# A change to a kernel

A Trainium2 kernel in raw Bass. Each change is traced through the code before it is run; then its result is given, and at the end why.

## The inputs

From the reference program:

~~~python
kernel_name = 'mk_macaron_d2_jaxref_r8_c3f962'
~~~

The reference program's inputs, by name, type and shape:

~~~text
L0_attn_x: float32 [16, 256, 128]
L0_attn_norm1_w: float32 [128]
L0_attn_Wx: float32 [128, 128]
L0_attn_Wy: float32 [128, 128]
L0_attn_conv_w: float32 [4, 128]
L0_attn_conv_b: float32 [128]
L0_attn_Wi: float32 [128, 128]
L0_attn_Wa: float32 [128, 128]
L0_attn_lam: float32 [128]
L0_attn_Wo: float32 [128, 128]
L0_attn_norm2_w: float32 [128]
L0_attn_Wg: float32 [128, 512]
L0_attn_Wu: float32 [128, 512]
L0_attn_Wd: float32 [512, 128]
L0_ffn_weight_q: int8 [128, 128]
L0_ffn_weight_scale: float32 [128]
L0_ffn_bias: float32 [128]
L1_attn_Wq: float32 [128, 128]
L1_attn_bq: float32 [128]
L1_attn_Wk: float32 [128, 128]
L1_attn_bk: float32 [128]
L1_attn_Wv: float32 [128, 128]
L1_attn_bv: float32 [128]
L1_attn_Wg: float32 [128, 128]
L1_attn_bg: float32 [128]
L1_attn_Wo: float32 [128, 128]
L1_attn_bo: float32 [128]
L1_ffn_Wg_s: float32 [256, 128]
L1_ffn_Wu_s: float32 [256, 128]
L1_ffn_Wd_s: float32 [128, 256]
L1_ffn_Wg: float32 [8, 256, 128]
L1_ffn_Wu: float32 [8, 256, 128]
L1_ffn_Wd: float32 [8, 128, 256]
L1_ffn_Wr: float32 [8, 128]
L1_ffn_rb: float32 [8]
~~~

## The kernel

This version passes the check below. Parts that the changes do not touch are left out, as marked.

~~~python
from contextlib import ExitStack
import concourse.bass as bass
from concourse import mybir
ALU = mybir.AluOpType
ACT = mybir.ActivationFunctionType
AX = mybir.AxisListType
F32 = mybir.dt.float32
BF16 = mybir.dt.bfloat16
I32 = mybir.dt.int32
U8 = mybir.dt.uint8
P = 128
B, S, D = 16, 256, 128
TOKENS = B * S
GROUP = 512
TILES = GROUP // P
GROUPS = TOKENS // GROUP
PAIRS = GROUPS // 2
# ... lines 18 to 22 left out
E_ROUTED, E_ALL, INNER = 8, 9, 256
IJ = INNER // P
SHARED = E_ROUTED
TOP_K = 2
NT = TOP_K * TOKENS // P + E_ROUTED
REGION = TOKENS + P
# ... lines 29 to 34 stand in the diff
C_CONST = 8.0
N1W, CW0, CB, LAM, N2W, BQ, BK, BG = 0, 1, 5, 6, 7, 8, 9, 10
NCOLS = 11
# ... lines 38 to 44 stand in the diff
        def sb(name, shape, dt=F32):
            return ctx.enter_context(nc.sbuf_tensor(name, shape, dt))
        def sem(name):
# ... lines 48 to 63 stand in the diff
        etabf = sb("etabf", [P, NT])
        stab = sb("stab", [P, NT])
# ... lines 66 to 76 stand in the diff
        wq = sb("wq", [P, P], BF16)
        cols = sb("cols", [P, NCOLS])
# ... lines 79 to 86 left out
        consts = sb("consts", [P, NCONST])
        ident = consts[:, K_ID:K_ID + P]
# ... lines 89 to 91 left out
        region = consts[:, K_REGION:K_REGION + E_ROUTED]
# ... lines 93 to 101 left out
        def two(name, shape, dt=F32):
            return [sb(f"{name}{h}", shape, dt) for h in range(2)]
# ... lines 104 to 106 left out
        m2 = two("m2", [P, TILES])
        mean = two("mean", [P, TILES])
# ... lines 109 to 115 stand in the diff
        qinv = two("qinv", [P, TILES])
        qt = two("qt", [P, TILES, P])
        qi = two("qi", [P, TILES, P], BF16)
        qit = two("qit", [P, GROUP], BF16)
        r2 = two("r2", [P, TILES])
        tt = two("tt", [P, TILES, P])
# ... lines 122 to 128 left out
        h1 = two("h1", [P, TILES, P])
# ... lines 130 to 134 left out
        across = two("across", [P, SEQS, P])
        tseg = two("tseg", [P, GROUP])
        tseg2 = two("tseg2", [P, GROUP // 2])
        probs = two("probs", [P, TILES, E_ROUTED])
        gt = [bufA[h][:, 0:256].rearrange("p (t e j) -> p t e j", t=TILES, e=E_ROUTED) for h in range(2)]
        eq = [bufB[h][:, 0:256].rearrange("p (t e j) -> p t e j", t=TILES, e=E_ROUTED) for h in range(2)]
        rank = two("rank", [P, TILES, E_ROUTED])
        chosen = two("chosen", [P, TILES, E_ROUTED], BF16)
        slot = two("slot", [P, TILES, E_ROUTED])
# ... lines 144 to 153 stand in the diff
        thid = two("thid", [P, INNER])
        thidt = two("thidt", [P, IJ, P])
        bank = [ctx.enter_context(nc.psum_tensor(f"bank{i}", [P, GROUP], F32)) for i in range(8)]
        def pb(h, k):
            return bank[4 * h + k]
# ... lines 159 to 186 left out
        s_pred = sem("s_pred"); s_cross = sem("s_cross"); s_cc = sem("s_cc"); s_o = sem("s_o")
        s_oc = sem("s_oc"); s_op = sem("s_op"); s_xbo = sem("s_xbo"); s_dg = sem("s_dg")
# ... lines 189 to 211 stand in the diff
            return buf[:, :].rearrange("p (b s) -> p b s", b=SEQS)
        def n(i, h, ph=0):
            return 2 * i + (h + 1 + GROUPS * ph)
        def tile_mm(pe, ps, lhs, rhs, w=P):
            for t in range(TILES):
                m = pe.matmul(ps[:, t * w:(t + 1) * w], lhs[:, t * P:(t + 1) * P], rhs, start=True, stop=True)
# ... lines 218 to 224 stand in the diff
                for t in range(TILES):
                    m = dve.bn_stats(stats[h][:, t, :], xg(i, h)[:, t, :])
                m.then_inc(s_stats, 1)
            for h in range(2):
                dve.wait_ge(s_stats, n(i, h, ph))
                dve.tensor_tensor(msum[h][:, :], stats[h][:, :, 1], stats[h][:, :, 4], ALU.add)
                dve.tensor_tensor(mdif[h][:, :], stats[h][:, :, 1], stats[h][:, :, 4], ALU.subtract)
                dve.tensor_tensor(m2[h][:, :], stats[h][:, :, 2], stats[h][:, :, 5], ALU.add).then_inc(s_mom, 1)
            for h in range(2):
                dve.wait_ge(s_mom, n(i, h, ph))
                dve.tensor_scalar(mean[h][:, :], msum[h][:, :], 0.5, None, ALU.mult)
                dve.scalar_tensor_tensor(out=mdif[h][:, :], in0=mdif[h][:, :], scalar=0.25, in1=mdif[h][:, :],
                                         op0=ALU.mult, op1=ALU.mult).then_inc(s_mean, 1)
            for h in range(2):
                dve.wait_ge(s_mean, n(i, h, ph))
                dve.scalar_tensor_tensor(out=var[h][:, :], in0=m2[h][:, :], scalar=1.0 / D, in1=mdif[h][:, :],
                                         op0=ALU.mult, op1=ALU.add).then_inc(s_mv, 1)
# ... lines 242 to 248 stand in the diff
            for h in range(2):
                pool.wait_ge(s_mv, n(i, h, ph))
# ... lines 251 to 253 left out
        def xt_tensor(pe, i, ph, k):
            for h in range(2):
                pe.wait_ge(s_xn, n(i, h, ph))
                transposes(pe, pb(h, 0), xn[h], ident).then_inc(s_xtr, 1)
        def xt_scalar(act, i, k):
            for h in range(2):
                act.wait_ge(s_xtr, n(i, h, k))
                act.activation(xt[h][:, :], pb(h, 0)[:, :], ACT.Copy).then_inc(s_xt, 1)
        block = ctx.enter_context(nc.Block())
        def quant_vector(dve, i, p, ph):
# ... lines 264 to 270 stand in the diff
                dve.tensor_scalar(qs[h][:, :], amax[h][:, :], Q_EPS, 1.0 / 127.0, ALU.max, ALU.mult).then_inc(s_qs, 1)
            for h in range(2):
                dve.wait_ge(s_qs, n(i, h, p))
                dve.reciprocal(qinv[h][:, :], qs[h][:, :]).then_inc(s_qinv, 1)
# ... lines 275 to 281 stand in the diff
                dve.wait_ge(s_qmul, n(i, h, p))
                dve.tensor_scalar(qt[h][:, :, :], qt[h][:, :, :], MAGIC - 128.0, MAGIC + 127.0,
                                  ALU.max, ALU.min).then_inc(s_qclip, 1)
            for h in range(2):
                dve.wait_ge(s_qclip, n(i, h, p))
                dve.tensor_scalar(qi[h][:, :, :], qt[h][:, :, :], -MAGIC, None, ALU.add).then_inc(s_qi, 1)
# ... lines 288 to 295 left out
            for h in range(2):
                dve.wait_ge(s_qz, n(i, h, p))
                dve.tensor_tensor(xg(i, h), xg(i, h), qt[h][:, :, :], ALU.add).then_inc(s_x, 1)
        def quant_gpsimd(pool, i, p, ph):
            ln_gpsimd(pool, i, ph)
            for h in range(2):
                pool.wait_ge(s_xn, n(i, h, ph))
                pool.tensor_tensor(xg(i, h), xg(i, h), half_qb[:, :, :], ALU.add).then_inc(s_qxb, 1)
# ... lines 304 to 310 left out
        def quant_scalar(act, i, p):
            for h in range(2):
                act.wait_ge(s_qtr, n(i, h, p))
                act.activation(qit[h][:, :], pb(h, 0)[:, 0:GROUP // 2].bitcast(BF16), ACT.Copy).then_inc(s_qit, 1)
        def l0_vector(dve, i, ph):
            ln_vector(dve, i, ph)
            for h in range(2):
# ... lines 318 to 324 stand in the diff
                    dve.wait_ge(s_xp, n(i, h))
# ... lines 326 to 343 left out
            for h in range(2):
                dve.wait_ge(s_scan, n(i, h))
                dve.wait_ge(s_yb, n(i, h))
# ... lines 347 to 353 stand in the diff
                for t in range(TILES):
                    m = dve.tensor_scalar(tt[h][:, t, :], h1[h][:, t, :], r2[h][:, t:t + 1], None, ALU.mult)
# ... lines 356 to 366 left out
        def l0_gpsimd(pool, i, ph):
            ln_gpsimd(pool, i, ph)
            for h in range(2):
                pool.wait_ge(s_rstd, n(i, h, ph))
                pool.tensor_tensor(r2[h][:, :], rstd[h][:, :], rstd[h][:, :], ALU.mult).then_inc(s_r2a, 1)
                pool.wait_ge(s_r2a, n(i, h))
                pool.tensor_tensor(r2[h][:, :], r2[h][:, :], var[h][:, :], ALU.mult).then_inc(s_r2b, 1)
                pool.wait_ge(s_r2b, 2 * (2 * i) + (2 * h + 1))
                pool.tensor_tensor(r2[h][:, :], r2[h][:, :], rms_eps[:, :], ALU.add).then_inc(s_r2b, 1)
                pool.wait_ge(s_r2b, 2 * (2 * i) + (2 * h + 2))
                pool.tensor_tensor(r2[h][:, :], r2[h][:, :], neg_half[:, :], ALU.pow).then_inc(s_r2, 1)
# ... lines 378 to 385 left out
            for h in range(2):
# ... lines 387 to 389 left out
                pool.tensor_tensor(r2[h][:, :], ss[h][:, :], neg_half[:, :], ALU.pow).then_inc(s_s2, 1)
            for h in range(2):
                pool.wait_ge(s_h1, n(i, h))
                pool.tensor_tensor(xg(i, h), xg(i, h), h1[h][:, :, :], ALU.add).then_inc(s_xh, 1)
        def l0_tensor(pe, i):
            for h in range(2):
                pe.wait_ge(s_t, n(i, h))
                transposes(pe, pb(h, 0), tt[h], ident).then_inc(s_ttr, 1)
# ... lines 398 to 409 left out
            for h in range(2):
                pe.wait_ge(s_u, n(i, h))
                transposes(pe, pb(h, 3), tt[h], ident).then_inc(s_utr, 1)
# ... lines 413 to 429 left out
        def l0_scalar(act, i):
            for h in range(2):
                act.wait_ge(s_ttr, n(i, h))
                act.activation(xt[h][:, :], pb(h, 0)[:, :], ACT.Copy).then_inc(s_tx, 1)
# ... lines 434 to 457 left out
            for h in range(2):
                act.wait_ge(s_utr, n(i, h))
                act.activation(xt[h][:, :], pb(h, 3)[:, :], ACT.Copy).then_inc(s_ut, 1)
# ... lines 461 to 463 left out
                    act.activation(gate[h][:, j, :], pb(h, 2 * (j % 2))[:, :], ACT.Gelu_apprx_tanh).then_inc(s_gelu, 1)
# ... lines 465 to 470 stand in the diff
                                  ALU.add).then_inc(s_rlb, 1)
            for h in range(2):
                dve.wait_ge(s_pr, n(i, h, p))
                pj = probs[h][:, :, None, :].to_broadcast([P, TILES, E_ROUTED, E_ROUTED])
                pe_ = probs[h][:, :, :, None].to_broadcast([P, TILES, E_ROUTED, E_ROUTED])
                dve.tensor_tensor(gt[h][:, :, :, :], pj, pe_, ALU.is_gt)
                dve.tensor_tensor(eq[h][:, :, :, :], pj, pe_, ALU.is_equal).then_inc(s_cmp, 1)
            for h in range(2):
                dve.wait_ge(s_cmp, n(i, h, p))
                dve.tensor_tensor(eq[h][:, :, :, :], eq[h][:, :, :, :],
                                  lower[:, None, :, :].to_broadcast([P, TILES, E_ROUTED, E_ROUTED]),
# ... lines 482 to 485 left out
            for h in range(2):
                dve.wait_ge(s_cms, n(i, h, p))
# ... lines 488 to 496 stand in the diff
                dve.wait_ge(s_slot, 2 * i + (h + 1 + (GROUPS + 1) * p))
                pref = pb(h, 1)[:, 0:(TILES + 1) * E_ROUTED].rearrange("p (t e) -> p t e", e=E_ROUTED)
                dve.tensor_tensor(slot[h][:, :, :], pref[:, 0:TILES, :],
                                  carry[h][:, None, :].to_broadcast([P, TILES, E_ROUTED]), ALU.add)
# ... lines 501 to 511 stand in the diff
                dve.tensor_reduce(score[:, i, h, :], scoref[h][:, :, :, :].rearrange("p r t e -> p (r t) e"),
                                  AX.X, ALU.add).then_inc(s_idx, 1)
            for j in range(IJ):
                for h in range(2):
                    dve.wait_ge(s_silu, 2 * IJ * i + (2 * j + h + 1 + GROUPS * IJ * p))
                    dve.wait_ge(s_su, 2 * IJ * i + (2 * j + h + 1 + GROUPS * IJ * p))
# ... lines 518 to 522 left out
            for h in range(2):
                dve.wait_ge(s_scat[h], 16 * TOP_K * TILES * (i + (1 + PAIRS * p)))
        def route_gpsimd(pool, i, p, ph):
# ... lines 526 to 538 stand in the diff
                pe.wait_ge(s_xt, n(i, h, [0, 2][p]))
                tile_mm(pe, pb(h, 1), xt[h], w_r[:, :], E_ROUTED).then_inc(s_rl, 1)
            def shared_up(j, h):
                if j:
                    pe.wait_ge(s_sh, 2 * IJ * i + (2 * (j - 1) + h + 1 + GROUPS * IJ * p))
# ... lines 544 to 561 left out
            for h in range(2):
                pe.wait_ge(s_sh, 2 * IJ * i + (2 * (IJ - 1) + h + 1 + GROUPS * IJ * p))
# ... lines 564 to 567 left out
                m.then_inc(s_sd, 1)
# ... lines 569 to 581 stand in the diff
                k[0] += 1
                ins.then_inc(s_tab, 1)
                dve.wait_ge(s_tab, k[0])
            def over_e(a, w):
                return a[:, None, :].to_broadcast([P, w, E_ROUTED])
            dve.wait_ge(s_slot, (GROUPS + 1) * (p + 1))
            done(dve.tensor_tensor(cnt[:, :], carry[0][:, :], region, ALU.subtract))
            dve.tensor_tensor(padidx[:, :], cnt[:, :], consts[:, K_PAD:K_PAD + E_ROUTED], ALU.add)
            done(dve.tensor_scalar(tl[:, 0, :], cnt[:, :], 1.0 / P, (P / 2 - 0.5) / P, ALU.mult, ALU.add))
# ... lines 591 to 623 stand in the diff
                return None
            return b, kk
        def step_value(eng, i, k, c):
            v = i * BLK + (k + c)
            return v if isinstance(v, int) else eng.snap(v)
        def over_blocks(eng, block_of):
            block_of(0)
            with eng.Fori(1, NB) as i:
                block_of(i)
            block_of(NB)
        def stages(i, k, *lagged):
            for d, stage in lagged:
                where = lag(i, k, d)
                if where:
                    stage(*where)
        def experts_sync(sp_, p):
            sp_.wait_ge(s_scat[0], 16 * TOP_K * TILES * PAIRS * (p + 1))
            sp_.wait_ge(s_scat[1], 16 * TOP_K * TILES * PAIRS * (p + 1))
            sp_.wait_ge(s_pad, 16 * E_ROUTED * (p + 1))
            sp_.wait_ge(s_tab, TAB * (p + 1))
            def block_of(i):
                for k in range(BLK):
                    if isinstance(i, int) and i >= NB:
# ... lines 647 to 653 stand in the diff
            pe.wait_ge(s_tab, TAB * (p + 1))
            pe.wait_ge(s_xsh, GROUPS * (p + 1))
            def block_of(i):
                loaded = i * 16 + 16 * (1 + NB * p)
                loaded = loaded if isinstance(i, int) else pe.snap(loaded)
                experts = {}
                def expert(b, k):
                    if (b is i, k) not in experts:
                        experts[b is i, k] = pe.value_load(etab[0:1, b, k:k + 1], min_val=0, max_val=E_ROUTED)
                    return experts[b is i, k]
                for k in range(BLK):
# ... lines 665 to 671 stand in the diff
                        pe.matmul(bank[kk % 2][:, :], tint[kk % 2][:, :],
                                  e_gu[:, e, :, :].rearrange("p a n -> p (a n)"), start=True, stop=True).then_inc(s_tgu, 1)
                    def transpose_hidden(b, kk):
                        pe.wait_ge(s_thid, v)
                        for j in range(IJ):
                            m = pe.transpose(bank[4 + kk % 2][:, j * P:(j + 1) * P], thid[kk % 2][:, j * P:(j + 1) * P], ident)
                        m.then_inc(s_tht, 1)
                    def down(b, kk):
                        e = expert(b, kk)
                        pe.wait_ge(s_thc, v)
                        if isinstance(i, int) and i == NB:
                            pe.wait_ge(s_tyc, b * BLK + kk + NT * p - 1 + AHEAD["s_tyc"])
                        for j in range(IJ):
                            m = pe.matmul(bank[6 + kk % 2][:, 0:P], thidt[kk % 2][:, j, :], e_dn[:, e, j, :],
                                          start=(j == 0), stop=(j == IJ - 1))
                        m.then_inc(s_tdn, 1)
                    stages(i, k, (0, transpose_in), (1, up), (2, transpose_hidden), (3, down))
            over_blocks(pe, block_of)
        def experts_scalar(act, p):
            def block_of(i):
                for k in range(BLK):
                    v = step_value(act, i, k, NT * p)
                    def silu(b, kk):
                        act.wait_ge(s_tgu, v)
                        act.activation(tsil[kk % 2][:, :], bank[kk % 2][:, 0:INNER], ACT.Silu).then_inc(s_tsil, 1)
                    def copy_hidden(b, kk):
# ... lines 698 to 714 stand in the diff
                        dve.tensor_tensor(thid[kk % 2][:, :], tsil[kk % 2][:, :], bank[kk % 2][:, INNER:2 * INNER],
                                          ALU.mult).then_inc(s_thid, 1)
                    def copy_out(b, kk):
                        dve.wait_ge(s_tdn, v)
                        turns = BLK // OUT_RING
                        if not (isinstance(b, int) and b == 0 and p == 0 and kk < OUT_RING):
                            dve.wait_ge(s_st[kk % OUT_RING], b * (16 * turns) + 16 * (kk // OUT_RING + turns * NB * p))
# ... lines 722 to 754 stand in the diff
        def halves(buf, w):
            return buf[:, :].rearrange("p (b two r) -> p b two r", two=2, r=w)
        def gla_vector(dve, i, ph):
            ln_vector(dve, i, ph)
            for h in range(2):
                dve.wait_ge(s_v, n(i, h))
                dve.tensor_tensor(hid[h][:, 0, :].rearrange("p (t d) -> p t d", t=TILES),
                                  pb(h, 0)[:, :].rearrange("p (t d) -> p t d", t=TILES),
                                  rows[:, None, R_BV:R_BV + P].to_broadcast([P, TILES, P]), ALU.add).then_inc(s_vb, 1)
# ... lines 764 to 802 left out
        def gla_gpsimd(pool, i, ph):
            ln_gpsimd(pool, i, ph)
            for h in range(2):
                pool.wait_ge(s_xn, n(i, h, ph))
                pool.tensor_tensor(xg(i, h), xg(i, h), rows[:, None, R_BO:R_BO + P].to_broadcast([P, TILES, P]),
                                   ALU.add).then_inc(s_xbo, 1)
# ... lines 809 to 854 left out
        def gla_scalar(act, i):
# ... lines 856 to 861 left out
            for h in range(2):
                act.wait_ge(s_cross, n(i, h))
                act.activation(across[h][:, :, :], pb(h, 0)[:, 0:SEQS * P].rearrange("p (b c) -> p b c", b=SEQS),
                               ACT.Copy).then_inc(s_cc, 1)
            for h in range(2):
                act.wait_ge(s_o, n(i, h))
                act.activation(bufE[h][:, :], pb(h, 1)[:, :], ACT.Copy).then_inc(s_oc, 1)
        @block.sync
        def _(sp_):
            for g in range(PAIRS):
                sp_.dma_start(x[:, g, :, :], x_in[:, g, :, :]).then_inc(s_load, 16)
            for dst, src in ((cols, cols_in), (rows, rows_in), (consts, consts_in)):
                sp_.dma_start(dst[:, :], src).then_inc(s_load, 16)
            sp_.dma_start(wq_int[:, :, :], wq64.bitcast(I32).rearrange("p (n w) -> p n w", w=2)).then_inc(s_load, 16)
            sp_.dma_start(masks_wide, masks_in).then_inc(s_load, 16)
            sp_.dma_start(w_sq[:, :, :], l0_sq).then_inc(s_load, 16)
            sp_.dma_start(w_gu[:, :, :], l0_gu).then_inc(s_load, 16)
            sp_.dma_start(w_dn[:, :, :], l0_dn).then_inc(s_load, 16)
            sp_.dma_start(w_r[:, :], moe_r).then_inc(s_load, 16)
# ... lines 881 to 893 stand in the diff
        @block.vector
        def _(dve):
            dve.sem_inc(s_thid, AHEAD["s_thid"])
            dve.sem_inc(s_tyc, AHEAD["s_tyc"])
# ... lines 898 to 900 left out
            dve.wait_ge(s_load, 16 * LOADS)
# ... lines 902 to 907 stand in the diff
                dve.tensor_scalar(half_qb[:, t, :], rows[:, R_QB:R_QB + P], 0.5, None, ALU.mult)
# ... lines 909 to 916 left out
            dve.wait_ge(s_x, GROUPS)
            with dve.Fori(0, PAIRS) as i:
                l0_vector(dve, i, 1)
            dve.wait_ge(s_x, 2 * GROUPS)
            with dve.Fori(0, PAIRS) as i:
                quant_vector(dve, i, 1, 2)
            dve.wait_ge(s_x, 3 * GROUPS)
            dve.tensor_copy(carry[0][:, :], region).then_inc(s_slot, 1)
            with dve.Fori(0, PAIRS) as i:
# ... lines 926 to 942 stand in the diff
            with dve.Fori(0, PAIRS) as i:
                route_vector(dve, i, 1, 5)
# ... lines 945 to 957 stand in the diff
            pool.memset(neg_half[:, :], -0.5).then_inc(s_pool_const, 1)
            pool.wait_ge(s_pool_const, 1)
            pool.wait_ge(s_const, 1)
            with pool.Fori(0, PAIRS) as i:
                quant_gpsimd(pool, i, 0, 0)
            with pool.Fori(0, PAIRS) as i:
                l0_gpsimd(pool, i, 1)
            with pool.Fori(0, PAIRS) as i:
                quant_gpsimd(pool, i, 1, 2)
# ... lines 967 to 984 stand in the diff
            pe.sem_inc(s_tdn, AHEAD["s_tdn"])
            pe.wait_ge(s_const, 1)
            with pe.Fori(0, PAIRS) as i:
                quant_tensor(pe, i, 0)
            with pe.Fori(0, PAIRS) as i:
                l0_tensor(pe, i)
            with pe.Fori(0, PAIRS) as i:
# ... lines 992 to 1002 left out
        def _(act):
            act.sem_inc(s_thc, AHEAD["s_thc"])
            act.sem_inc(s_tsil, AHEAD["s_tsil"])
# ... lines 1006 to 1026 left out
def kernel(**inputs):
# ... lines 1028 to 1039 left out
    row = np.arange(P)[:, None]
    levels = []
    for lv in range(LEVELS - 1):
        w = 1 << lv
        col = np.arange(64)[None, :] // w
        levels.append(np.tile((row // w == 2 * col), (1, TILES)))
    levels.append(np.tile(row == np.arange(P)[None, :], (1, TILES)))
    masks = np.concatenate(levels, axis=1).astype(np.int32)
    ee = np.arange(E_ROUTED)
    region = np.tile(ee * REGION, (P, 1))
# ... lines 1050 to 1056 stand in the diff
        "cols_in": np.stack([v["L0_attn_norm1_w"], *v["L0_attn_conv_w"], v["L0_attn_conv_b"], v["L0_attn_lam"],
                             v["L0_attn_norm2_w"], v["L1_attn_bq"], v["L1_attn_bk"], v["L1_attn_bg"]], axis=1),
        "rows_in": across(v["L0_ffn_weight_scale"], v["L0_ffn_bias"], v["L1_attn_bv"], v["L1_attn_bo"], v["L1_ffn_rb"]),
        "l0_sq": np.stack([v["L0_attn_" + k] for k in ("Wx", "Wy", "Wi", "Wa", "Wo")], axis=1),
        "l0_gu": np.stack([v["L0_attn_Wg"], v["L0_attn_Wu"]], axis=1),
        "l0_dn": v["L0_attn_Wd"].reshape(HJ, P, D).transpose(1, 0, 2),
        "l1_sq": np.stack([v["L1_attn_" + k] for k in ("Wq", "Wk", "Wv", "Wg", "Wo")], axis=1),
        "moe_gu": gate_up.transpose(3, 0, 1, 2),
        "moe_dn": down.transpose(2, 0, 1).reshape(IJ, P, E_ALL, D).transpose(1, 2, 0, 3),
        "moe_r": v["L1_ffn_Wr"].T,
        "consts_in": consts,
        "masks_in": masks,
    }
    nc = bacc.Bacc("TRN2", target_bir_lowering=False, num_devices=1)
    args, feed = [], {}
# ... lines 1072 to 1079 stand in the diff
    got = r.results[0]["out"]
    return c(got.reshape(P, PAIRS, 2, TILES, D).transpose(1, 2, 3, 0, 4).reshape(B, S, D))
~~~

## The check

Each version is built for the chip and then run in the instruction-level simulator with its race detector on. The run must end, and the outputs must be finite and agree with the reference within bounds. A version can fail by a data race, a semaphore race, a deadlock, NaN or inf, wrong values, a read of memory that it has not written, or a refusal by the build. The simulator fills memory that was never written with NaN and refuses most reads of bytes that still belong to an earlier tile.

## Change 1, to the kernel above

~~~diff
--- before.py
+++ after.py
@@ -29,6 +29,7 @@
 BLK = 8
 OUT_RING = 4
 NB = NT // BLK
+ROW = D + 1
 LEVELS = 7
 LN_EPS, RMS_EPS, Q_EPS = 1e-5, 1e-6, 1e-6
 MAGIC = 1.5 * 2.0 ** 23
@@ -38,7 +39,8 @@
 R_WS, R_QB, R_BV, R_BO, R_RB = 0, P, 2 * P, 3 * P, 4 * P
 NROWS = 4 * P + E_ROUTED
 K_ID, K_BEFORE, K_LOWER, K_REGION, K_PAD, K_J, K_J128 = 0, P, 2 * P, 2 * P + 64, 2 * P + 72, 2 * P + 80, 2 * P + 80 + NT
-NCONST = 2 * P + 80 + 2 * NT
+K_TOKEN = K_J128 + NT
+NCONST = K_TOKEN + TOKENS // P
 def macaron_kernel(nc, x_in, wq64, cols_in, rows_in, l0_sq, l0_gu, l0_dn, l1_sq, moe_gu, moe_dn, moe_r,
                    consts_in, masks_in, rows_by_expert, rows_done, out):
     with ExitStack() as ctx:
@@ -48,16 +50,12 @@
             return ctx.enter_context(nc.semaphore(name))
         ctx.enter_context(nc.allow_low_precision(reason="whole numbers below 2^24"))
         x = sb("x", [P, PAIRS, 2, GROUP])
-        first2 = sb("first2", [P, PAIRS, 2, TOP_K * TILES * E_ROUTED])
-        place = sb("place", [P, PAIRS, 2, TILES * E_ROUTED])
         score = sb("score", [P, PAIRS, 2, TOP_K * TILES])
-        gidx = sb("gidx", [P, PAIRS, 2, TOP_K * TILES], I32)
         carry = [sb(f"carry{h}", [P, E_ROUTED]) for h in range(2)]
         cnt = sb("cnt", [P, E_ROUTED])
         tl = sb("tl", [P, 4, E_ROUTED])
         tiles_e = sb("tiles_e", [P, E_ROUTED])
         cum = sb("cum", [P, E_ROUTED])
-        start_row = sb("start_row", [P, E_ROUTED])
         padidx = sb("padidx", [P, E_ROUTED], I32)
         cmp = sb("cmp", [P, NT, E_ROUTED])
         cmpt = sb("cmpt", [P, NT, E_ROUTED])
@@ -66,11 +64,10 @@
         rtabf = sb("rtabf", [P, NT])
         etab = sb("etab", [P, NB, BLK], I32)
         rtab = sb("rtab", [P, NB, BLK], I32)
-        comp = sb("comp", [P, PAIRS * 2, TILES * E_ROUTED])
-        comp2 = sb("comp2", [P, PAIRS * 2, TOP_K, TILES * E_ROUTED])
-        zeros = sb("zeros", [P, P])
+        padding = sb("padding", [P, ROW])
+        zero_col = sb("zero_col", [P, 1])
+        scratch2 = [sb(f"scratch2{h}", [P, 1]) for h in range(2)]
         ones8 = sb("ones8", [P, E_ROUTED])
-        half8 = sb("half8", [P, TOP_K * TILES])
         ones_bf = sb("ones_bf", [P, P], BF16)
         before_bf = sb("before_bf", [P, P], BF16)
         wq_int = sb("wq_int", [P, P, 2], I32)
@@ -109,7 +106,7 @@
         var = two("var", [P, TILES])
         ve = two("ve", [P, TILES])
         rstd = two("rstd", [P, TILES])
-        xn = two("xn", [P, TILES, P])
+        xn = two("xn", [P, TILES, ROW])
         xt = two("xt", [P, GROUP])
         amax = two("amax", [P, TILES])
         qs = two("qs", [P, TILES])
@@ -144,10 +141,11 @@
         slotf = two("slotf", [P, TOP_K, TILES, E_ROUTED])
         scoref = two("scoref", [P, TOP_K, TILES, E_ROUTED])
         sidx = two("sidx", [P, TOP_K * TILES], I32)
-        gi = two("gi", [P, TOP_K * TILES], I32)
-        sc = two("sc", [P, TOP_K * TILES])
+        first2 = two("first2", [P, TOP_K, TILES, E_ROUTED])
+        xn2 = two("xn2", [P, TILES, ROW])
         got = two("got", [P, TOP_K * TILES, P])
-        tin = [sb(f"tin{k}", [P, P]) for k in range(BLK)]
+        tin = [sb(f"tin{k}", [P, ROW]) for k in range(BLK)]
+        tdst = [sb(f"tdst{k}", [P, 1], I32) for k in range(BLK)]
         tout = [sb(f"tout{k}", [P, P]) for k in range(OUT_RING)]
         tint = two("tint", [P, P])
         tsil = two("tsil", [P, INNER])
@@ -189,23 +187,21 @@
         s_rl = sem("s_rl"); s_rlb = sem("s_rlb"); s_pr = sem("s_pr"); s_cmp = sem("s_cmp")
         s_cml = sem("s_cml"); s_cms = sem("s_cms"); s_rank = sem("s_rank"); s_first2 = sem("s_first2")
         s_pref = sem("s_pref"); s_slot = sem("s_slot"); s_prod = sem("s_prod"); s_idx = sem("s_idx")
-        s_place = sem("s_place")
+        s_ids = sem("s_ids"); s_xn2 = sem("s_xn2"); s_carry = sem("s_carry")
         s_scat = [sem(f"s_scat{h}") for h in range(2)]
         s_tab = sem("s_tab")
-        s_zero = sem("s_zero"); s_zfill = sem("s_zfill"); s_pad = sem("s_pad")
+        s_zero = sem("s_zero"); s_padding = sem("s_padding"); s_zfill = sem("s_zfill"); s_pad = sem("s_pad")
         s_sg = sem("s_sg"); s_su = sem("s_su"); s_silu = sem("s_silu"); s_sh = sem("s_sh"); s_sd = sem("s_sd")
         s_xsh = sem("s_xsh")
-        s_gi = sem("s_gi"); s_sc = sem("s_sc"); s_add0 = sem("s_add0"); s_add1 = sem("s_add1")
+        s_add0 = sem("s_add0"); s_add1 = sem("s_add1")
         s_got = [sem(f"s_got{h}") for h in range(2)]
         s_in = [sem(f"s_in{k}") for k in range(BLK)]
         s_st = [sem(f"s_st{k}") for k in range(OUT_RING)]
         s_tt = sem("s_tt"); s_ttc = sem("s_ttc"); s_tgu = sem("s_tgu"); s_tsil = sem("s_tsil")
         s_thid = sem("s_thid"); s_tht = sem("s_tht"); s_thc = sem("s_thc"); s_tdn = sem("s_tdn")
-        s_tyc = sem("s_tyc")
+        s_tyc = sem("s_tyc"); s_tdst = sem("s_tdst")
         s_out = sem("s_out")
         LOADS = 13
-        rows_done_flat = rows_done
-        rows_done = rows_done.rearrange("(b k p) d -> p b k d", b=NB, k=BLK)
         def xg(i, h):
             return x[:, i, h, :].rearrange("p (t d) -> p t d", t=TILES)
         def seqs(buf):
@@ -218,7 +214,7 @@
             return m
         def transposes(pe, ps, src, idn):
             for t in range(TILES):
-                m = pe.transpose(ps[:, t * P:(t + 1) * P], src[:, t, :], idn)
+                m = pe.transpose(ps[:, t * P:(t + 1) * P], src[:, t, 0:P], idn)
             return m
         def ln_vector(dve, i, ph):
             for h in range(2):
@@ -242,7 +238,7 @@
             for h in range(2):
                 dve.wait_ge(s_rstd, n(i, h, ph))
                 for t in range(TILES):
-                    m = dve.tensor_scalar(xn[h][:, t, :], xg(i, h)[:, t, :], mean[h][:, t:t + 1],
+                    m = dve.tensor_scalar(xn[h][:, t, 0:D], xg(i, h)[:, t, :], mean[h][:, t:t + 1],
                                           rstd[h][:, t:t + 1], ALU.subtract, ALU.mult)
                 m.then_inc(s_xn, 1)
         def ln_gpsimd(pool, i, ph):
@@ -264,7 +260,7 @@
             ln_vector(dve, i, ph)
             for h in range(2):
                 dve.wait_ge(s_xn, n(i, h, ph))
-                dve.tensor_reduce(amax[h][:, :], xn[h][:, :, :], AX.X, ALU.max,
+                dve.tensor_reduce(amax[h][:, :], xn[h][:, :, 0:D], AX.X, ALU.max,
                                   apply_absolute_value=True).then_inc(s_amax, 1)
             for h in range(2):
                 dve.wait_ge(s_amax, n(i, h, p))
@@ -275,7 +271,7 @@
             for h in range(2):
                 dve.wait_ge(s_qinv, n(i, h, p))
                 for t in range(TILES):
-                    m = dve.tensor_scalar(qt[h][:, t, :], xn[h][:, t, :], qinv[h][:, t:t + 1], MAGIC,
+                    m = dve.tensor_scalar(qt[h][:, t, :], xn[h][:, t, 0:D], qinv[h][:, t:t + 1], MAGIC,
                                           ALU.mult, ALU.add)
                 m.then_inc(s_qmul, 1)
             for h in range(2):
@@ -318,7 +314,7 @@
                 dve.wait_ge(s_r2, n(i, h))
                 dve.wait_ge(s_xn, n(i, h, ph))
                 for t in range(TILES):
-                    m = dve.tensor_scalar(tt[h][:, t, :], xn[h][:, t, :], r2[h][:, t:t + 1], None, ALU.mult)
+                    m = dve.tensor_scalar(tt[h][:, t, :], xn[h][:, t, 0:D], r2[h][:, t:t + 1], None, ALU.mult)
                 m.then_inc(s_t, 1)
             for k in range(PAD):
                 for h in range(2):
@@ -347,7 +343,7 @@
                 dve.tensor_tensor(bufE[h][:, :], bufE[h][:, :], bufC[h][:, :], ALU.mult).then_inc(s_hy, 1)
             for h in range(2):
                 dve.wait_ge(s_mix, n(i, h))
-                dve.tensor_tensor(h1[h][:, :, :], xn[h][:, :, :],
+                dve.tensor_tensor(h1[h][:, :, :], xn[h][:, :, 0:D],
                                   pb(h, 1)[:, :].rearrange("p (t d) -> p t d", t=TILES), ALU.add).then_inc(s_h1, 1)
             for h in range(2):
                 dve.wait_ge(s_s2, n(i, h))
@@ -465,6 +461,10 @@
         def route_vector(dve, i, p, ph):
             ln_vector(dve, i, ph)
             for h in range(2):
+                ids = consts[:, K_TOKEN:].rearrange("p (a h t) -> p a h t", h=2, t=TILES)[:, i, h, :]
+                dve.tensor_scalar(xn[h][:, :, D], ids, 0.0, None, ALU.add)
+                dve.tensor_scalar(xn2[h][:, :, D], ids, float(TOKENS), None, ALU.add).then_inc(s_ids, 1)
+            for h in range(2):
                 dve.wait_ge(s_rl, n(i, h, p))
                 dve.tensor_tensor(probs[h][:, :, :], pb(h, 1)[:, 0:TILES * E_ROUTED].rearrange("p (t e) -> p t e", t=TILES),
                                   rows[:, None, R_RB:R_RB + E_ROUTED].to_broadcast([P, TILES, E_ROUTED]),
@@ -488,9 +488,8 @@
                 dve.tensor_reduce(rank[h][:, :, :], gt[h][:, :, :, :], AX.X, ALU.add).then_inc(s_rank, 1)
             for h in range(2):
                 dve.wait_ge(s_rank, n(i, h, p))
-                f2 = first2[:, i, h, :].rearrange("p (r t e) -> p r t e", r=TOP_K, t=TILES)
                 for r in range(TOP_K):
-                    dve.tensor_scalar(f2[:, r, :, :], rank[h][:, :, :], float(r), None, ALU.is_equal)
+                    dve.tensor_scalar(first2[h][:, r, :, :], rank[h][:, :, :], float(r), None, ALU.is_equal)
                 dve.tensor_scalar(chosen[h][:, :, :], rank[h][:, :, :], float(TOP_K), None, ALU.is_lt).then_inc(s_first2, 1)
             for h in range(2):
                 dve.wait_ge(s_pref, n(i, h, p))
@@ -501,11 +500,12 @@
                 dve.tensor_tensor(carry[1 - h][:, :], carry[h][:, :], pref[:, TILES, :], ALU.add).then_inc(s_slot, 1)
             for h in range(2):
                 dve.wait_ge(s_slot, 2 * i + (h + 2 + (GROUPS + 1) * p))
-                f2 = first2[:, i, h, :].rearrange("p (r t e) -> p r t e", r=TOP_K, t=TILES)
                 bc = [P, TOP_K, TILES, E_ROUTED]
-                dve.tensor_tensor(slotf[h][:, :, :, :], f2, slot[h][:, None, :, :].to_broadcast(bc), ALU.mult)
-                dve.tensor_tensor(scoref[h][:, :, :, :], f2, probs[h][:, None, :, :].to_broadcast(bc),
-                                  ALU.mult).then_inc(s_prod, 1)
+                dve.tensor_tensor(slotf[h][:, :, :, :], first2[h][:, :, :, :], slot[h][:, None, :, :].to_broadcast(bc), ALU.mult)
+                for r in range(TOP_K):
+                    m = dve.scalar_tensor_tensor(out=scoref[h][:, r, :, :], in0=first2[h][:, r, :, :], scalar=0.5,
+                                                 in1=probs[h][:, :, :], op0=ALU.mult, op1=ALU.mult)
+                m.then_inc(s_prod, 1)
             for h in range(2):
                 dve.wait_ge(s_prod, n(i, h, p))
                 dve.tensor_reduce(sidx[h][:, :], slotf[h][:, :, :, :].rearrange("p r t e -> p (r t) e"), AX.X, ALU.add)
@@ -526,13 +526,13 @@
             ln_gpsimd(pool, i, ph)
             for h in range(2):
                 pool.wait_ge(s_idx, n(i, h, p))
-                pool.tensor_tensor(place[:, i, h, :].rearrange("p (t e) -> p t e", t=TILES), slot[h][:, :, :],
-                                   region[:, None, :].to_broadcast([P, TILES, E_ROUTED]), ALU.subtract).then_inc(s_place, 1)
+                pool.wait_ge(s_xn2, n(i, h, p))
+                pool.sem_inc(s_carry, 1)
                 for r in range(TOP_K):
                     for t in range(TILES):
                         k = r * TILES + t
                         pool.indirect_dma_start(out=rows_by_expert, out_offset=bass.IndirectOffsetOnAxis(
-                            ap=sidx[h][:, k:k + 1], axis=0), in_=xn[h][:, t, :], in_offset=None).then_inc(s_scat[h], 16)
+                            ap=sidx[h][:, k:k + 1], axis=0), in_=(xn, xn2)[r][h][:, t, :], in_offset=None).then_inc(s_scat[h], 16)
         def route_tensor(pe, i, p, ph):
             xt_tensor(pe, i, ph, [0, 2][p])
             for h in range(2):
@@ -569,13 +569,16 @@
         def route_scalar(act, i, p):
             xt_scalar(act, i, [0, 2][p])
             for h in range(2):
+                act.wait_ge(s_ids, n(i, h, p))
+                act.activation(xn2[h][:, :, 0:D], xn[h][:, :, 0:D], ACT.Copy).then_inc(s_xn2, 1)
+            for h in range(2):
                 act.wait_ge(s_rlb, n(i, h, p))
                 act.activation(probs[h][:, :, :], probs[h][:, :, :], ACT.Sigmoid).then_inc(s_pr, 1)
             for j in range(IJ):
                 for h in range(2):
                     act.wait_ge(s_sg, 2 * IJ * i + (2 * j + h + 1 + GROUPS * IJ * p))
                     act.activation(gate[h][:, j, :], pb(h, 2)[:, :], ACT.Silu).then_inc(s_silu, 1)
-        TAB = 10
+        TAB = 9
         def tables_vector(dve, p):
             k = [TAB * p]
             def done(ins):
@@ -591,33 +594,24 @@
             done(dve.tensor_scalar(tl[:, 1, :], tl[:, 0, :], MAGIC, None, ALU.add))
             done(dve.tensor_scalar(tiles_e[:, :], tl[:, 1, :], -MAGIC, None, ALU.add))
             done(dve.tensor_tensor_scan(cum[:, :], ones8[:, :], tiles_e[:, :], 0.0, ALU.mult, ALU.add))
-            dve.tensor_tensor(tl[:, 2, :], cum[:, :], tiles_e[:, :], ALU.subtract)
             done(dve.tensor_tensor(cmp[:, :, :], consts[:, K_J:K_J + NT, None].to_broadcast([P, NT, E_ROUTED]),
                                    over_e(cum, NT), ALU.is_ge))
-            dve.tensor_scalar(start_row[:, :], tl[:, 2, :], float(P), None, ALU.mult)
             dve.tensor_tensor(cmpt[:, :, :], cmp[:, :, :], over_e(tiles_e, NT), ALU.mult)
             dve.tensor_reduce(etab[:, :, :].rearrange("p a b -> p (a b)"), cmp[:, :, :], AX.X, ALU.add)
             done(dve.tensor_reduce(etabf[:, :], cmp[:, :, :], AX.X, ALU.add))
             dve.tensor_reduce(stab[:, :], cmpt[:, :, :], AX.X, ALU.add)
-            dve.wait_ge(s_place, GROUPS * (p + 1))
-            dve.tensor_tensor(comp[:, :, :].rearrange("p g (t e) -> p (g t) e", e=E_ROUTED),
-                              place[:, :, :, :].rearrange("p a h (t e) -> p (a h t) e", e=E_ROUTED),
-                              over_e(start_row, PAIRS * 2 * TILES), ALU.add)
             done(dve.scalar_tensor_tensor(out=rtabf[:, :], in0=etabf[:, :], scalar=float(REGION),
                                           in1=consts[:, K_J128:K_J128 + NT], op0=ALU.mult, op1=ALU.add))
-            dve.scalar_tensor_tensor(out=rtab[:, :, :].rearrange("p a b -> p (a b)"), in0=stab[:, :], scalar=-float(P),
-                                     in1=rtabf[:, :], op0=ALU.mult, op1=ALU.add)
-            done(dve.tensor_tensor(comp2[:, :, :, :],
-                                   first2[:, :, :, :].rearrange("p a h (r c) -> p (a h) r c", r=TOP_K),
-                                   comp[:, :, None, :].to_broadcast([P, PAIRS * 2, TOP_K, TILES * E_ROUTED]), ALU.mult))
-            done(dve.tensor_reduce(gidx[:, :, :, :].rearrange("p a h k -> p (a h k)"),
-                                   comp2[:, :, :, :].rearrange("p g r (t e) -> p (g r t) e", e=E_ROUTED), AX.X, ALU.add))
+            done(dve.scalar_tensor_tensor(out=rtab[:, :, :].rearrange("p a b -> p (a b)"), in0=stab[:, :], scalar=-float(P),
+                                          in1=rtabf[:, :], op0=ALU.mult, op1=ALU.add))
         def pad_gpsimd(pool, p):
             pool.wait_ge(s_tab, TAB * p + 2)
+            pool.wait_ge(s_padding, 1)
             for e in range(E_ROUTED):
                 pool.indirect_dma_start(out=rows_by_expert, out_offset=bass.IndirectOffsetOnAxis(
-                    ap=padidx[:, e:e + 1], axis=0), in_=zeros[:, 0:P], in_offset=None).then_inc(s_pad, 16)
-        AHEAD = {"s_thid": 1, "s_thc": 2, "s_tht": 1, "s_tyc": 3, "s_tsil": 1, "s_tdn": 3}
+                    ap=padidx[:, e:e + 1], axis=0), in_=padding[:, :], in_offset=None).then_inc(s_pad, 16)
+        LAG_ST = 4
+        AHEAD = {"s_thid": 1, "s_thc": 2, "s_tht": 1, "s_tyc": LAG_ST, "s_tsil": 1, "s_tdn": 3}
         def lag(i, k, d):
             b, kk = (i, k - d) if k >= d else (i - 1, k - d + BLK)
             if isinstance(i, int) and not 0 <= b < NB:
@@ -647,7 +641,7 @@
                         continue
                     row = sp_.value_load(rtab[0:1, i, k:k + 1], min_val=0, max_val=E_ROUTED * REGION + (E_ROUTED - 1) * P)
                     if not (isinstance(i, int) and i == 0 and p == 0):
-                        sp_.wait_ge(s_tt, i * BLK + (k + 1 - BLK + NT * p))
+                        sp_.wait_ge(s_tdst, i * BLK + (k + 1 - BLK + NT * p))
                     sp_.dma_start(tin[k][:, :], rows_by_expert[bass.ds(row, P), :]).then_inc(s_in[k], 16)
             over_blocks(sp_, block_of)
         def experts_tensor(pe, p):
@@ -665,7 +659,7 @@
                     v = step_value(pe, i, k, NT * p)
                     def transpose_in(b, kk):
                         pe.wait_ge(s_in[kk], loaded)
-                        pe.transpose(bank[2 + kk % 2][:, 0:P], tin[kk][:, :], ident).then_inc(s_tt, 1)
+                        pe.transpose(bank[2 + kk % 2][:, 0:P], tin[kk][:, 0:D], ident).then_inc(s_tt, 1)
                     def up(b, kk):
                         e = expert(b, kk)
                         pe.wait_ge(s_ttc, v)
@@ -698,17 +692,27 @@
                         act.wait_ge(s_tht, v)
                         act.activation(thidt[kk % 2][:, :, :], bank[4 + kk % 2][:, 0:INNER].rearrange("p (j c) -> p j c", j=IJ),
                                        ACT.Copy).then_inc(s_thc, 1)
+                    stages(i, k, (1, silu), (2, copy_hidden))
+            over_blocks(act, block_of)
+        def experts_gpsimd(pool, p):
+            def block_of(i):
+                for k in range(BLK):
+                    v = step_value(pool, i, k, NT * p + 1)
                     def store(b, kk):
-                        act.wait_ge(s_tyc, v)
-                        act.dma_start(rows_done[:, b, kk, :], tout[kk % OUT_RING][:, :]).then_inc(s_st[kk % OUT_RING], 16)
-                    stages(i, k, (1, silu), (2, copy_hidden), (4, store))
-            over_blocks(act, block_of)
+                        pool.wait_ge(s_tyc, v)
+                        pool.sem_inc(s_carry, 1)
+                        pool.indirect_dma_start(out=rows_done, out_offset=bass.IndirectOffsetOnAxis(
+                            ap=tdst[kk][:, 0:1], axis=0), in_=tout[kk % OUT_RING][:, :], in_offset=None
+                            ).then_inc(s_st[kk % OUT_RING], 16)
+                    stages(i, k, (LAG_ST, store))
+            over_blocks(pool, block_of)
         def experts_vector(dve, p):
             def block_of(i):
                 for k in range(BLK):
                     v = step_value(dve, i, k, NT * p + 1)
                     def copy_in(b, kk):
                         dve.wait_ge(s_tt, v)
+                        dve.tensor_copy(tdst[kk][:, :], tin[kk][:, D:ROW]).then_inc(s_tdst, 1)
                         dve.tensor_copy(tint[kk % 2][:, :], bank[2 + kk % 2][:, 0:P]).then_inc(s_ttc, 1)
                     def hidden(b, kk):
                         dve.wait_ge(s_tsil, v)
@@ -722,33 +726,26 @@
                         dve.tensor_copy(tout[kk % OUT_RING][:, :], bank[6 + kk % 2][:, 0:P]).then_inc(s_tyc, 1)
                     stages(i, k, (0, copy_in), (1, hidden), (3, copy_out))
             over_blocks(dve, block_of)
-        def fetch_vector(dve, i, p, after=None):
+        def stored(eng, p):
+            for k in range(OUT_RING):
+                eng.wait_ge(s_st[k], 16 * (NT // OUT_RING) * (p + 1))
+        def fetch_sync(sp_, i, p, after=None):
             for h in range(2):
                 if after is not None:
-                    dve.wait_ge(s_add1, n(after, h))
-                dve.tensor_copy(gi[h][:, :], gidx[:, i, h, :]).then_inc(s_gi, 1)
-        def fetch_gpsimd(pool, i, p):
-            for h in range(2):
-                pool.wait_ge(s_gi, n(i, h, p))
-                pool.tensor_tensor(sc[h][:, :], score[:, i, h, :], half8[:, :], ALU.mult).then_inc(s_sc, 1)
-                for k in range(TOP_K * TILES):
-                    pool.indirect_dma_start(out=got[h][:, k, :], out_offset=None, in_=rows_done_flat,
-                                            in_offset=bass.IndirectOffsetOnAxis(ap=gi[h][:, k:k + 1], axis=0)
-                                            ).then_inc(s_got[h], 16)
-        def stored(pool, p):
-            for k in range(OUT_RING):
-                pool.wait_ge(s_st[k], 16 * (NT // OUT_RING) * (p + 1))
+                    sp_.wait_ge(s_add1, n(after, h, p))
+                for r in range(TOP_K):
+                    src = rows_done[r * TOKENS:(r + 1) * TOKENS, :].rearrange("(a h t p) d -> p a h t d", h=2, t=TILES, p=P)
+                    sp_.dma_start(got[h][:, r * TILES:(r + 1) * TILES, :], src[:, i, h, :, :]).then_inc(s_got[h], 16)
         def combine_vector(dve, i, p):
             for r in range(TOP_K):
                 for h in range(2):
                     if r == 0:
-                        dve.wait_ge(s_sc, n(i, h, p))
-                        dve.wait_ge(s_got[h], 16 * TOP_K * TILES * (i + (1 + PAIRS * p)))
+                        dve.wait_ge(s_got[h], 16 * TOP_K * (i + (1 + PAIRS * p)))
                     else:
                         dve.wait_ge(s_add0, n(i, h, p))
                     for t in range(TILES):
                         k = r * TILES + t
-                        m = dve.scalar_tensor_tensor(out=xg(i, h)[:, t, :], in0=got[h][:, k, :], scalar=sc[h][:, k:k + 1],
+                        m = dve.scalar_tensor_tensor(out=xg(i, h)[:, t, :], in0=got[h][:, k, :], scalar=score[:, i, h, k:k + 1],
                                                      in1=xg(i, h)[:, t, :], op0=ALU.mult, op1=ALU.add)
                     m.then_inc(s_add1 if r else s_add0, 1)
         COPIES = LEVELS + 1
@@ -881,13 +878,18 @@
             sp_.dma_start(a_sq[:, :, :], l1_sq).then_inc(s_load2, 16)
             sp_.dma_start(e_gu[:, :, :, :], moe_gu).then_inc(s_load2, 16)
             sp_.dma_start(e_dn[:, :, :, :], moe_dn).then_inc(s_load2, 16)
+            sp_.wait_ge(s_padding, 1)
             sp_.wait_ge(s_zero, 1)
             for e in range(E_ROUTED):
                 first = E_ROUTED * REGION + e * P
-                sp_.dma_start(rows_by_expert[first:first + P, :], zeros[:, :]).then_inc(s_zfill, 16)
+                sp_.dma_start(rows_by_expert[first:first + P, :], padding[:, :]).then_inc(s_zfill, 16)
             sp_.wait_ge(s_zfill, 16 * E_ROUTED)
-            experts_sync(sp_, 0)
-            experts_sync(sp_, 1)
+            for p in range(2):
+                experts_sync(sp_, p)
+                stored(sp_, p)
+                fetch_sync(sp_, 0, p)
+                with sp_.Fori(1, PAIRS) as i:
+                    fetch_sync(sp_, i, p, after=i - 1)
             sp_.wait_ge(s_add1, GROUPS * 2)
             sp_.dma_start(out, x[:, :, :, :]).then_inc(s_out, 16)
             sp_.wait_ge(s_out, 16)
@@ -902,6 +904,8 @@
             dve.tensor_copy(wq[:, :], wq_int[:, :, 0])
             dve.tensor_copy(ident_bf[:, :], ident)
             dve.tensor_copy(masks[:, :], masks_wide)
+            dve.tensor_scalar(padding[:, D:ROW], consts[:, K_TOKEN:K_TOKEN + 1], float(TOP_K * TOKENS), None, ALU.add
+                              ).then_inc(s_padding, 1)
             dve.tensor_copy(before_bf[:, :], consts[:, K_BEFORE:K_BEFORE + P])
             for t in range(TILES):
                 dve.tensor_scalar(half_ws[:, t, :], rows[:, R_WS:R_WS + P], 0.5, None, ALU.mult)
@@ -926,17 +930,12 @@
                 route_vector(dve, i, 0, 3)
             tables_vector(dve, 0)
             experts_vector(dve, 0)
-            fetch_vector(dve, 0, 0)
-            def recurrence(i, more):
+            with dve.Fori(0, PAIRS) as i:
                 combine_vector(dve, i, 0)
-                if more:
-                    fetch_vector(dve, i + 1, 0, after=i)
-                else:
-                    dve.wait_ge(s_add1, n(i, 1))
+                for h in range(2):
+                    dve.wait_ge(s_add1, n(i, h))
+                    dve.memset(scratch2[h][:, :], 0.0)
                 gla_vector(dve, i, 4)
-            with dve.Fori(0, PAIRS - 1) as i:
-                recurrence(i, True)
-            recurrence(PAIRS - 1, False)
             dve.wait_ge(s_tab, TAB)
             dve.wait_ge(s_x, 4 * GROUPS)
             dve.tensor_copy(carry[0][:, :], region).then_inc(s_slot, 1)
@@ -945,13 +944,12 @@
             tables_vector(dve, 1)
             experts_vector(dve, 1)
             with dve.Fori(0, PAIRS) as i:
-                fetch_vector(dve, i, 1)
                 combine_vector(dve, i, 1)
         @block.gpsimd
         def _(pool):
-            pool.memset(zeros[:, :], 0.0).then_inc(s_zero, 1)
+            pool.memset(padding[:, 0:D], 0.0)
+            pool.memset(zero_col[:, :], 0.0).then_inc(s_zero, 1)
             pool.memset(ones8[:, :], 1.0)
-            pool.memset(half8[:, :], 0.5)
             pool.memset(ones_bf[:, :], 1.0)
             pool.memset(ln_eps[:, :], LN_EPS)
             pool.memset(rms_eps[:, :], RMS_EPS)
@@ -967,18 +965,13 @@
             with pool.Fori(0, PAIRS) as i:
                 route_gpsimd(pool, i, 0, 3)
             pad_gpsimd(pool, 0)
-            stored(pool, 0)
-            fetch_gpsimd(pool, 0, 0)
-            with pool.Fori(0, PAIRS - 1) as i:
-                fetch_gpsimd(pool, i + 1, 0)
+            experts_gpsimd(pool, 0)
+            with pool.Fori(0, PAIRS) as i:
                 gla_gpsimd(pool, i, 4)
-            gla_gpsimd(pool, PAIRS - 1, 4)
             with pool.Fori(0, PAIRS) as i:
                 route_gpsimd(pool, i, 1, 5)
             pad_gpsimd(pool, 1)
-            stored(pool, 1)
-            with pool.Fori(0, PAIRS) as i:
-                fetch_gpsimd(pool, i, 1)
+            experts_gpsimd(pool, 1)
         @block.tensor
         def _(pe):
             pe.sem_inc(s_tht, AHEAD["s_tht"])
@@ -1050,7 +1043,8 @@
     consts = np.concatenate([np.eye(P), row < np.arange(P)[None, :],
                              np.tile((ee[None, :] < ee[:, None]).reshape(1, -1), (P, 1)),
                              region, region + row, np.tile(np.arange(NT), (P, 1)),
-                             np.tile(np.arange(NT) * P, (P, 1))], axis=1).astype(np.float32)
+                             np.tile(np.arange(NT) * P, (P, 1)),
+                             np.arange(TOKENS).reshape(TOKENS // P, P).T], axis=1).astype(np.float32)
     arrays = {
         "x_in": tokens(v["L0_attn_x"].reshape(TOKENS, D)),
         "wq64": v["L0_ffn_weight_q"].T.astype(np.int64),
@@ -1072,8 +1066,8 @@
     for name, a in arrays.items():
         feed[name] = c(a)
         args.append(nc.dram_tensor(name, a.shape, mybir.dt.from_np(a.dtype), kind="ExternalInput").ap())
-    args.append(nc.dram_tensor("rows_by_expert", ((E_ROUTED + 1) * REGION, D), F32, kind="Internal").ap())
-    args.append(nc.dram_tensor("rows_done", (NT * P, D), F32, kind="Internal").ap())
+    args.append(nc.dram_tensor("rows_by_expert", ((E_ROUTED + 1) * REGION, ROW), F32, kind="Internal").ap())
+    args.append(nc.dram_tensor("rows_done", (TOP_K * TOKENS + P, D), F32, kind="Internal").ap())
     args.append(nc.dram_tensor("out", (P, PAIRS, 2, GROUP), F32, kind="ExternalOutput").ap())
     macaron_kernel(nc, *args)
     r = run(nc, [feed], core_ids=[0])
~~~

### Trace

1. Hunks in order.
- Constants: `ROW = 129`, `K_TOKEN`, and `NCONST` grows by 32.
- Buffers: `place`, `gidx`, `comp`, `comp2`, `zeros`, `gi`, `sc` go. `first2` becomes per half. `padding`, `zero_col`, `scratch2`, `xn2`, `tdst` arrive. `xn` and `tin` are 129 wide.
- Semaphores: `s_place`, `s_gi`, `s_sc` go; `s_ids`, `s_xn2`, `s_carry`, `s_padding`, `s_tdst` arrive.
- Readers of `xn` are cut to `0:D`.
- Route: token ids enter column D, ranks scatter from `xn` or `xn2`, scores are halved.
- Tables: `TAB` 10 to 9.
- Experts: stores move from scalar to gpsimd as scatters by `tdst`; `s_tyc` ahead becomes 4; `tin` is released by `s_tdst`.
- Fetch: plain sync DMAs replace gathers. The main streams are reordered. `rows_done` has 8192 + 128 rows.

2. Do the ids match the layout? `np.arange(TOKENS).reshape(32, P).T` puts p + 128c in column c, and `(a h t)` gives c = 8a + 4h + t. The fetch view `"(a h t p) d -> p a h t d"` uses the same number. Rank 1 adds 4096 and is fetched from `r * TOKENS`. Values stay below 2^24, so the F32 to I32 copy is exact. Match.

3. Route ordering. Vector writes `xn[..., D]` and `xn2[..., D]`, then increments `s_ids` once per half: i=0 gives 1, 2; i=3 gives 7, 8; p=1 starts at 9, equal to `n(i, h, p)`. Scalar waits on it and copies `xn` 0:D, which the same vector queue wrote earlier. Gpsimd waits for `s_idx`, issued later on vector, and `s_xn2`, so all 129 columns of both sources are complete. Can the next trip overwrite them during a scatter? Vector ends with `s_scat[h]` at 128*(i+1+4p), eight DMAs of 16 each, before the next trip. Closed. Column D is not among the bytes that the transposes read (`0:P`).

4. `first2[h]` is written before `chosen`, whose `s_first2` leads through the prefix product to `s_pref` and `s_slot`, for which vector waits before `slotf`. The removed `place` was the last pool reader of `slot`, so dropping `s_place` leaves no reader behind.

5. Count of `done`: cnt 1, tl0 2, tl1 3, tiles_e 4, cum 5, cmp 6, etabf 7, rtabf 8, rtab 9. `padidx` precedes the second, and pad waits for `TAB * p + 2`. `stab` is issued before the eighth, whose wait precedes the rtab instruction. `TAB = 9` agrees.

6. Padding. Gpsimd writes `padding[:, 0:D]`, then increments `s_zero` on the following memset; vector writes column D after the 13 loads (4+3+6) and increments `s_padding`. Sync waits for both. Gpsimd waits for `s_pool_const` from a later memset and for `s_padding`. Each core takes its share of memsets in order, so a completed later one covers the earlier one. All 129 columns exist before use.

7. Store thresholds. Store T runs at step T+4 with v = T+4+72p+1; `s_tyc` holds 4 + 72p + T + 1 after copy T. For T=0: 5 and 5. For T=71: at i=9, k=3, v=76 and 4+72=76. At p=1, T=0: 77 and 77. For k of 4 and up at i=9, `lag` returns None. The tail wait of `down` for T is T-1+4, which is copy T-2, the bank's former tile. Agrees.

8. Rings. `tout` slot T%4: vector waits for 16*(T//4) before overwriting; the last totals are 18 stores per slot, and `stored` asks for `16 * 18 * (p + 1)`. One store per slot is in flight, as the DMA page of the Trainium skill demands for a shared semaphore. `tdst[kk]` is rewritten at step T+8; copy_out T+4 at step T+7 already waited for store T. At p=1 tile 4 reuses the slot of tile 68, whose store copy_out 0 at step 3 awaited. Closed.

9. `tin` reuse: sync waits for `s_tdst` ≥ T-7, which is the copy of tile T-8. Vector did that copy after `s_tt`, so the transpose had also finished. `tdst` is visible to gpsimd because the later `s_tyc` comes from the same FIFO engine.

10. Is every fetched row written? Each of 4096 tokens has one slot per rank, in some expert tile. Rows 0 to 8191 are all covered. Padding rows carry 8192 + q, inside 8320. Tiles past the total read 8*REGION + 128m with m below 8, which the fill covers with 8*128 rows.

11. Duplicates? Within one tile the padding positions are consecutive, at most 128 from one pad block, so ids are unique inside one DMA. Across tiles they are not: with about four trailing all-padding tiles, stores T and T+1 both write rows 8192 to 8319, and gpsimd waits only for `s_tyc` between them. The skill says that two DMAs on one queue are not ordered. So the final bytes of the dummy rows are unordered, though never read, and the values written come from zero rows. Whether the detector follows scatter destinations row by row, and whether it orders one queue's writes, is not shown by the code. This stays open as the main risk, a race on bytes without a reader.

12. Fetch. Two DMAs of 16 per half match `16 * TOP_K * (i + (1 + PAIRS * p))`: 32 at i=0, 128 at i=3, 160 at p=1. Fetch i waits for `s_add1` of i-1, so `got` is free and only one pair is in flight. At p=1 the first fetch follows `stored(sp_, 1)`, which follows vector work issued after its wait for the last `s_add1` of p=0. Phase 1 stores come after phase 0 fetches, since vector consumed `s_got` first.

13. Combine reads `scalar=score[:, i, h, k:k + 1]` with i in a register. The previous code used a static `sc`. A [P,1] F32 scalar is legal; the skill does not say that a register address is refused. `score` was complete through `s_idx`, the scatter and `s_scat`. The factor 0.5 is applied once, in `scoref`.

14. Progress: gpsimd pads, stores, then does gla; vector combines, then does gla; sync fetches i+1 once vector has added i. No engine waits on something placed behind its own wait. `s_carry` is never waited on.

15. Space. Removed is about 7.1 KB per partition (2048+1024+1024+2048+512 and small ones); added is about 5.4 KB (`xn2` 4128, `first2` 512, `padding` 516, ids 128). Net shrink.

16. Weighing: thresholds, coverage and values close. The riskiest new access is the scatter into shared dummy rows (step 11), which no printed wait orders; it affects no value, and a flagged race there is the main alternative. The register-addressed scalar is a smaller build risk. The riskiest access that matters, the plain fetch of `rows_done`, is closed by `eng.wait_ge(s_st[k], 16 * (NT // OUT_RING) * (p + 1))`. The forecast is a pass, with moderate confidence.

Verdict before the run: it passes the check (chance of passing: 63 in 100).

### Result

The version failed with a data race.

~~~text
RaceCondition: Single-core race (core 0)
WRITE(rows_done) without proper synchronization with prior op WRITE(rows_done) that updates s_st3 to 64, but this WRITE only waited on s_st3 >= 48. Both are SDMA packets (numbered per (queue, engine) ring, over the whole run, in the order their producers registered them): prior is packet #87 on SWDGE queue 0 (qPoolDynamic) engine 1; current is packet #89 on SWDGE queue 0 (qPoolDynamic) engine 15: different SDMA engines of one queue, and nothing but a waited semaphore orders packets across engines. Remedy: wait the earlier DMA's semaphore before issuing the later one, or keep every packet of on [cut]
Prior Instruction I-3021 :  PL DMACopy out=[dt.float32@rows_done_set:[[128, 8320], [1, 128]]] in=[dt.float32@tout3_set:[[128, 128], [1, 128]], dt.int32@tdst7_set:[[1, 128], [1, 1]], R[Pool_last_index_3019]] queue=qPoolDynamic mode=Copy oob_is_err=True cce_op=AluOpType.bypass single_packet=False ant_dge_precooked=False  update:S[s_st3]+=16
Current Instruction I-3035 :  PL DMACopy out=[dt.float32@rows_done_set:[[128, 8320], [1, 128]]] in=[dt.float32@tout1_set:[[128, 128], [1, 128]], dt.int32@tdst1_set:[[1, 128], [1, 1]], R[Pool_last_index_3033]] queue=qPoolDynamic mode=Copy oob_is_err=True cce_op=AluOpType.bypass single_packet=False ant_dge_precooked=False  update:S[s_st1]+=16
~~~

## Trying a fix

Step 11 found it: `I-3021` (`tout3`, `tdst7`, `s_st3` to 64) is store 15, `I-3035` (`tout1`, `tdst1`) store 17, knowing only 48 through copy 15. Padding rows collide across engines 1 and 15. The message's remedy is cut. Each store must await its predecessor; the unconditional chain covers every pair.

~~~diff
--- before.py
+++ after.py
@@ -701,4 +701,8 @@
                     def store(b, kk):
                         pool.wait_ge(s_tyc, v)
+                        turns = BLK // OUT_RING
+                        if not (isinstance(b, int) and b == 0 and p == 0 and kk == 0):
+                            pool.wait_ge(s_st[(kk - 1) % OUT_RING],
+                                         b * (16 * turns) + 16 * ((kk - 1) // OUT_RING + 1 + turns * NB * p))
                         pool.sem_inc(s_carry, 1)
                         pool.indirect_dma_start(out=rows_done, out_offset=bass.IndirectOffsetOnAxis(
~~~

Store 16 now waits for `s_st3` at 64 and store 17 for `s_st0` at 80, so all earlier stores have landed. Store 0 of the second pass waits for 288 on slot 3, its total. The next increment of a waited slot is issued three stores later, so none is uncounted and unordered. A wait names an already issued DMA, so no cycle arises. The new register expressions and faults hidden later, such as the fetches, remain risks. Chance of passing: 82 in 100.

The patched version passed the check.

The pass confirms that ordering each store after the previous one ends the reported race; the patched version was not run on a chip. The cure is real but adds more order than needed: stores of full tiles, which share no row, wait as well, and the overlap of up to four stores is given up. "Each store must await its predecessor" is too strong: distinct ids in `padding[:, D:ROW]` for each pad and fill block, with more rows in `rows_done` to hold them, are another place to mend. "The message's remedy is cut" is also too strong: only its second alternative is cut, and the first, to wait for the earlier DMA's semaphore before issuing the later one, is printed and is what the patch does.

## Why change 1 failed

The Trainium skill's DMA page gives the rule: across engines nothing but a waited completion semaphore orders two writes. Before the change, `rows_done[:, b, kk, :]` gave each tile its own 128 rows, so no two stores of a pass could meet.

On a chip the result would be unharmed (not run): fetches stop at row 8191, and the colliding rows are unread. Only the checker objects.

The trace in hindsight. Step 11 found the shared rows and the missing wait, then left them open: "Whether the detector follows scatter destinations row by row ... is not shown by the code." Step 16 turned that into a pass. Step 11 had already cited that DMAs on one queue are unordered, and the check names data races without exempting unread bytes. That was enough to forecast a failure by a data race.

Step 11 also looked only at "about four trailing all-padding tiles". `padidx` places padding after each expert's rows, so a partly filled last tile of an expert carries the same ids. Tiles 15 and 17 of 72 likely are such tiles. A detector treating the destination as the whole tensor would likely have objected at the first few stores, so it appears to follow rows.

The recounted thresholds in steps 5, 7, 8 and 12 hold, and the patched version passed without changing them.

To carry over. When plain stores are turned into a scatter, list the destination rows of padding entries across all DMAs in flight, partly filled tiles included; under this check, two DMAs that write the same dummy row need a completion wait between them, even when nobody reads the row.
